# A change to a kernel

A Trainium2 kernel in raw Bass. Each change is traced through the code before it is run; then its result is given, and at the end why.

## The inputs

From the reference program:

~~~python
kernel_name = 'mk_conv_preact_d4_conv_nchw16_r4_534e66'
~~~

The reference program's inputs, by name, type and shape:

~~~text
x: float32 [8, 16, 32, 32]
L0_conv_W: float32 [4, 4, 48, 48, 3, 3]
L0_conv_b: float32 [4, 4, 48]
L1_conv_K: float32 [3, 3, 16, 16]
L3_conv_W: float32 [4, 4, 48, 48, 3, 3]
L3_conv_b: float32 [4, 4, 48]
~~~

## The kernel

This version passes the check below.

~~~python
from contextlib import ExitStack
import numpy as np
import concourse.bass as bass
from concourse import mybir
F32 = mybir.dt.float32
F16 = mybir.dt.float16
ALU = mybir.AluOpType
ACT = mybir.ActivationFunctionType
AX = mybir.AxisListType
COLS, ROWS = 4, 4
N_GRID = COLS * ROWS
C = 16
RIGHT, UP, DOWN = range(3)
IMAGES, SIDE = 8, 32
HALVES = 2
NI = IMAGES // HALVES
PAIRS = SIDE // 2
PITCH = SIDE + 2
STORED = PAIRS + 1
PIX = PAIRS * SIDE
Q = 2 * C
TAPS = 6
W_SCALE = 256.0
GN_EPS = 1e-05
BANKS = 8
T_RING = 4
W_RING = 6
RAW_RING = 3
COPIED_BY = {
    (0, 0): ("dve", "dve", "act"),
    (0, 1): ("dve", "act", "sp"),
    (0, 2): ("dve", "act", "sp"),
    (3, 0): ("dve", ("act", "act", "dve", "dve")),
    (3, 1): ("dve", ("act", "act", "dve", "dve")),
    (3, 2): ("dve", ("act", "act", "dve", "dve")),
}
ENTRY_SHARE = 3
NOT_PACKED = ((1, 0), (1, 1), (3, 1), (3, 2))
COPIED_COLS = (0, COLS - 1)
ORDER = sorted(((c, r) for c in range(COLS) for r in range(ROWS)), key=lambda cr: (2 * cr[0] + cr[1], cr[0]))
def streams_in(c, r):
    if c == 0:
        return [DOWN]
    return [RIGHT] + [UP] * (r < ROWS - 1) + [DOWN] * (r > 0)
def streams_out(c, r):
    if c == COLS - 1:
        return [RIGHT] if r == ROWS - 1 else [DOWN]
    return [RIGHT] + [UP] * (r > 0) + [DOWN] * (r < ROWS - 1)
def copied(c, r):
    return [DOWN] if c in COPIED_COLS and DOWN in streams_out(c, r) else []
def copied_by(c, r, n, t):
    who = COPIED_BY[c, r][n]
    return who if isinstance(who, str) else who[t]
def target(c, r, stream):
    return {RIGHT: (c + 1, r), UP: (c + 1, r - 1), DOWN: (c, r + 1)}[stream]
ONE, TWO, TWO_PACKED, THREE, THREE_PACKED = range(5)
def scheme(c, r):
    plain = (c, r) in NOT_PACKED
    return {1: ONE, 2: TWO if plain else TWO_PACKED, 3: THREE if plain else THREE_PACKED}[len(streams_in(c, r))]
def places(c, r, stream):
    ins = streams_in(c, r)
    i = ins.index(stream)
    if len(ins) == 1:
        return [(0, 0, 0), (1, 1, 0), (0, 2, 0)]
    if len(ins) == 2:
        return [(0, i, 0), (1, 2 + i, 0)]
    return [(0, i, 0), (1, i, 1)]
def products(how):
    def taps(rows, plane, first):
        return [(rows, plane, tap % 2, tap // 2, first + tap) for tap in range(TAPS)]
    if how == ONE:
        return taps(3 * Q, 0, 0)
    if how == TWO:
        return taps(4 * Q, 0, 0) + taps(2 * Q, 0, TAPS)
    if how == TWO_PACKED:
        return taps(4 * Q, 0, 0) + [(4 * Q, 1, 0, dx, TAPS + dx) for dx in range(3)]
    if how == THREE:
        return taps(3 * Q, 0, 0) + taps(3 * Q, 1, 0) + taps(3 * Q, 0, TAPS)
    return taps(4 * Q, 0, 0) + [(3 * Q, 2, off, 0, 2 * TAPS + off) for off in range(2)] + taps(4 * Q, 1, TAPS)
WEIGHTS = {
    ONE: (3 * Q, TAPS, [(slice(2 * Q, 3 * Q), slice(0, TAPS), slice(0, TAPS))]),
    TWO: (4 * Q, TAPS, [(slice(0, 2 * Q), slice(0, TAPS), slice(TAPS, 2 * TAPS))]),
    TWO_PACKED: (4 * Q, TAPS, [(slice(2 * Q * off, 2 * Q * off + 2 * Q), slice(off, TAPS, 2), slice(TAPS, TAPS + 3))
                               for off in range(2)]),
    THREE: (3 * Q, TAPS, [(slice(0, 3 * Q), slice(0, TAPS), slice(TAPS, 2 * TAPS))]),
    THREE_PACKED: (4 * Q, 2 * TAPS + 2, [(slice(3 * Q, 4 * Q), slice(0, 2 * TAPS), slice(0, 2 * TAPS)),
                                         (slice(0, 3 * Q), slice(2 * TAPS, 2 * TAPS + 2), slice(2 * TAPS, 2 * TAPS + 2))]),
}
BLOCKS = 2 * TAPS + 2
TILES = {1: 4, 2: 2, 3: 1}
PACK_BANK = 0
PACK_FAR = 4
PACK_EARLY = 2
CONV = (-1, -1)
SETS = [("L0", c, r) for c, r in ORDER] + [("L1",) + CONV] + [("L3", c, r) for c, r in ORDER]
def set_shape(s):
    if s[0] == "L1":
        return 1, 1
    return len(streams_in(*s[1:])), len(streams_out(*s[1:]))
def scheme_of(s):
    return ONE if s[0] == "L1" else scheme(*s[1:])
def banks_of(n_out):
    return NI // TILES[n_out]
BUSY_N = 256
GROUPS = {(0, 0): 1, (0, 1): 1, (0, 2): 2}
NORM_BUSY = (10, 0, 10)
CONV_BUSY = (0, 0)
GATES_BUSY = 0
ENTRY_BUSY = (28, 0)
CELL_BUSY = {(3, 2, 0): 14, (3, 2, 1): 2, (3, 3, 0): 2, (3, 3, 1): 10}
BOTH = None
def program_order():
    first, second = ([("cell", i, b) for i in range(n, n + N_GRID) for b in range(HALVES)] for n in (0, N_GRID + 1))
    return ([("norm", 0, BOTH)] + first + [("norm", 1, BOTH)] + [("conv", N_GRID, b) for b in range(HALVES)] +
            [("norm", 2, BOTH), ("gates", 2, BOTH), ("norm", 3, BOTH)] + second)
def jobs_of(st):
    return {"norm": 2, "gates": 1, "conv": 1}.get(st[0]) or banks_of(set_shape(SETS[st[1]])[1])
def build(nc, x, weights, biases, consts, out):
    with ExitStack() as ctx:
        def sb(name, shape, dt):
            return ctx.enter_context(nc.sbuf_tensor(name, shape, dt))
        def sem(name):
            return ctx.enter_context(nc.semaphore(name))
        res = sb("res", [128, HALVES, PIX], F32)
        inp = [[sb(f"inp{b}{r}", [128, NI, 2, STORED, PITCH], F16) for r in range(ROWS)] for b in range(HALVES)]
        cell_out = [[sb(f"cell_out{b}{k}", [128, NI, 2, STORED, PITCH], F16) for k in range(2)] for b in range(HALVES)]
        normed16 = [sb(f"normed16_{b}", [128, 2, STORED, PITCH], F16) for b in range(HALVES)]
        normed = sb("normed", [128, HALVES, PIX], F32)
        zeros = sb("zeros", [128, BUSY_N], F16)
        act_out = sb("act_out", [128, T_RING, PIX], F32)
        raw = sb("raw", [128, RAW_RING, BLOCKS * 3 * Q], F32)
        w16 = sb("w16", [128, W_RING, BLOCKS * 3 * Q], F16)
        shifts = {(b, r): sb(f"shifts{b}{r}", [3 * Q, NI, STORED, SIDE], F16) for b in range(HALVES) for r in range(1, ROWS - 1)}
        bias = sb("bias", [128, 2 * COLS * ROWS], F32)
        const = sb("const", [128, 257], F32)
        averager, partner, row_mask = const[:, 0:128], const[:, 128:256], const[:, 256:257]
        stat6 = sb("stat6", [128, HALVES, 6], F32)
        own = sb("own", [128, HALVES, 2], F32)
        mean, offset, share, var4, root, inverse, better, scale = (
            sb(name, [128, HALVES], F32) for name in
            ("mean", "offset", "share", "var4", "root", "inverse", "better", "scale"))
        rowsum = sb("rowsum", [128, HALVES, SIDE], F32)
        prod = sb("prod", [128, HALVES, PIX], F32)
        gate = sb("gate", [128, HALVES, PAIRS], F32)
        bank = [ctx.enter_context(nc.psum_tensor(f"bank{i}", [128, PIX], F32)) for i in range(BANKS)]
        x_loaded = [sem(f"x_loaded{b}") for b in range(HALVES)]
        consts_loaded = sem("consts_loaded")
        raw_loaded = [sem(f"raw_loaded{i}") for i in range(RAW_RING)]
        raw_scaled = sem("raw_scaled")
        raw_high = sem("raw_high")
        low_step = sem("low_step")
        weights_ready = sem("weights_ready")
        zeroed = sem("zeroed")
        zeros_ready = sem("zeros_ready")
        sums_ready = sem("sums_ready")
        act_bank_read = sem("act_bank_read")
        dve_bank_read = sem("dve_bank_read")
        high_done = sem("high_done")
        cell_written = sem("cell_written")
        dve_step = sem("dve_step")
        stat_ready = sem("stat_ready")
        var_ready = sem("var_ready")
        root_ready = sem("root_ready")
        rowsum_ready = sem("rowsum_ready")
        high_split = sem("high_split")
        low_split = sem("low_split")
        dve_shifted = sem("dve_shifted")
        act_shifted = sem("act_shifted")
        dve_entered = sem("dve_entered")
        act_entered = sem("act_entered")
        stored = sem("stored")
        dve_shift_done = sem("dve_shift_done")
        act_shift_done = sem("act_shift_done")
        packed_early = sem("packed_early")
        packed = sem("packed")
        dve_moved = sem("dve_moved")
        act_moved = sem("act_moved")
        moved = {(b, r, s): sem(f"moved{b}_{r}_{s}") for b in range(HALVES) for r in range(ROWS) for s in range(3)}
        program = program_order()
        order = [(st, k) for st in program for k in range(jobs_of(st))]
        jobs = {st: [j for j, (o, _) in enumerate(order) if o == st] for st in program}
        emptied, counts = {}, {act_bank_read: 0, dve_bank_read: 0}
        for st in program:
            signal = act_bank_read if st[0] == "cell" else dve_bank_read
            for j in jobs[st]:
                counts[signal] += 1
                emptied[j] = (signal, counts[signal])
        norms = [st for st in program if st[0] == "norm"]
        feeds = {0: 0, 1: N_GRID, 3: N_GRID + 1}
        entries = [(i, b) for i in feeds.values() for b in range(HALVES)]
        halves = {b: [st for st in program if st[0] == "cell" and st[2] == b] for b in range(HALVES)}
        def moves(st):
            _, i, b = st
            _, c, r = SETS[i]
            outs = streams_out(c, r)
            tiles = TILES[len(outs)]
            source = cell_out[b][cell_no[st] % 2]
            each = NI // tiles
            found = []
            for s in sorted(outs, reverse=True):
                g = outs.index(s)
                tc, tr = target(c, r, s)
                if tc == COLS:
                    continue
                together = len(streams_in(tc, tr)) == 3
                for n, (part, quad, plane) in enumerate(places(tc, tr, s)[:1 if together else None]):
                    parts, planes = (slice(0, 2),) * 2 if together else (slice(part, part + 1), slice(plane, plane + 1))
                    for t in range(tiles):
                        if s in copied(c, r) and copied_by(c, r, n, t) != "sp":
                            continue
                        for par in range(2):
                            p = 128 // tiles * t + Q * g + C * par
                            d = Q * quad + C * par
                            found.append((moved[b, tr, s], source[p:p + C, 0:each, parts, 0:PAIRS],
                                          inp[b][tr][d:d + C, t * each:t * each + each, planes, par:par + PAIRS]))
            return found
        def copies(st, engine, k):
            _, i, b = st
            _, c, r = SETS[i]
            outs = streams_out(c, r)
            tiles = TILES[len(outs)]
            each = NI // tiles
            source = cell_out[b][cell_no[st] % 2]
            found = []
            for s in copied(c, r):
                tc, tr = target(c, r, s)
                for n, (part, quad, plane) in enumerate(places(tc, tr, s)):
                    for t in range(tiles):
                        if copied_by(c, r, n, t) != engine:
                            continue
                        p = 128 // tiles * t + Q * outs.index(s)
                        first = k + 1 - min(group_of(st), each)
                        to = inp[b][tr][:, t * each + first:t * each + k + 1, plane]
                        found.append(((to[Q * quad:Q * quad + Q, :, 1:STORED], source[p:p + Q, first:k + 1, part, 0:PAIRS]),
                                      (to[Q * quad:Q * quad + C], source[p:p + C, first:k + 1, part])))
            return found
        def group_of(st):
            return GROUPS.get(SETS[st[1]][1:], NI)
        copiers = {"dve": (dve_shift_done, dve_moved), "act": (act_shift_done, act_moved)}
        cells = [st for st in program if st[0] == "cell"]
        cell_no = {st: n for b in range(HALVES) for n, st in enumerate(halves[b])}
        packing = [st for st in cells if scheme(*SETS[st[1]][1:]) in (TWO_PACKED, THREE_PACKED)]
        packed_at = {}
        for st in packing:
            n, (_, c, r) = program.index(st), SETS[st[1]]
            def newest(streams):
                sources = [{RIGHT: (c - 1, r), UP: (c - 1, r + 1), DOWN: (c, r - 1)}[s] for s in streams]
                return max(m for m, o in enumerate(program[:n])
                           if o[0] == "cell" and o[2] == st[2] and SETS[o[1]][1:] in sources)
            ins = streams_in(c, r)
            if len(ins) == 3:
                at = program[max(n - PACK_EARLY, newest(ins[:2]) + 2)]
                packed_at.setdefault((at, 0), []).append(("early", st))
                ins = ins[2:]
            near = newest(ins) > n - PACK_FAR
            at = program[n - (1 if near else 2)]
            soon = DOWN in ins and DOWN in copied(c, r - 1)
            packed_at.setdefault((at, 0 if soon else min(PACK_BANK, len(jobs[at]) - 1) + 1), []).append(("late", st))
        places_of = sorted(packed_at, key=lambda a: (program.index(a[0]), a[1]))
        late = [st for place in places_of for which, st in packed_at[place] if which == "late"]
        early = [st for place in places_of for which, st in packed_at[place] if which == "early"]
        pack_no = {st: n + 1 for n, st in enumerate(late)}
        early_no = {st: n + 1 for n, st in enumerate(early)}
        copying = [st for st in cells if copied(*SETS[st[1]][1:])]
        copied_before = {st: sum(len(jobs[o]) for o in copying[:n]) for n, st in enumerate(copying)}
        totals = {}
        arrivals, left, copied_from = {}, {}, {}
        for st in cells:
            _, i, b = st
            _, c, r = SETS[i]
            if (c, r) != (0, 0):
                for s in streams_in(c, r):
                    arrivals[st, s] = []
                    if r and s in copied(c, r - 1) and s == DOWN:
                        if (b, r, s) in totals:
                            arrivals[st, s].append((moved[b, r, s], totals[b, r, s]))
                        above = next(o for o in halves[b] if SETS[o[1]] == (SETS[i][0], c, r - 1))
                        copied_from[st, s] = above
                        arrivals[st, s] += [(done, copied_before[above] + len(jobs[above])) for _, done in copiers.values()]
                    else:
                        arrivals[st, s].append((moved[b, r, s], totals[b, r, s]))
            for s in streams_out(c, r):
                tc, tr = target(c, r, s)
                n = len([m for m in moves(st) if m[0] is moved[b, tr, s]]) if tc < COLS else 0
                if n:
                    totals[b, tr, s] = totals.get((b, tr, s), 0) + 16 * n
                    left.setdefault(st, []).append((moved[b, tr, s], totals[b, tr, s]))
            if st in copied_before:
                left.setdefault(st, []).extend((done, copied_before[st] + len(jobs[st])) for _, done in copiers.values())
        def written(st):
            return emptied[jobs[st][-1]][1]
        block = ctx.enter_context(nc.Block())
        @block.sync
        def _(sp):
            def load_weights(i):
                rows, blocks, _ = WEIGHTS[scheme_of(SETS[i])]
                width = blocks * set_shape(SETS[i])[1] * Q
                if i >= RAW_RING:
                    sp.wait_ge(weights_ready, i - RAW_RING + 1)
                sp.dma_start(raw[0:rows, i % RAW_RING, 0:width], weights[i, 0:rows, 0:width]).then_inc(
                    raw_loaded[i % RAW_RING], 16)
            for b in range(HALVES):
                sp.dma_start(res[:, b, :], x[b]).then_inc(x_loaded[b], 16)
            sp.dma_start(const[:, :], consts).then_inc(consts_loaded, 16)
            sp.dma_start(bias[:, :], biases).then_inc(consts_loaded, 16)
            for i in range(RAW_RING):
                load_weights(i)
            ahead = RAW_RING
            for st in cells:
                sp.wait_ge(cell_written, written(st))
                for signal, source, to in moves(st):
                    sp.dma_start(to, source).then_inc(signal, 16)
                while st[2] == 0 and ahead < len(SETS) and ahead <= st[1] + RAW_RING:
                    load_weights(ahead)
                    ahead += 1
            for b in range(HALVES):
                sp.dma_start(out[b], res[:, b, :]).then_inc(stored, 16)
            sp.wait_ge(stored, 16 * HALVES)
        @block.gpsimd
        def _(pool):
            pool.memset(zeros[:, :], 0.0).then_inc(zeros_ready, 1)
            for b in range(HALVES):
                last = pool.memset(normed16[b][:, :, :, :], 0.0)
            last.then_inc(zeroed, 1)
            for b in range(HALVES):
                for r in range(ROWS):
                    pool.memset(inp[b][r][:, :, 0, 0:STORED:PAIRS, :], 0.0)
                    last = pool.memset(inp[b][r][:, :, 1, 0:STORED:PAIRS, :], 0.0)
            last.then_inc(zeroed, 1)
            n_lows = 0
            for i, s in enumerate(SETS):
                rows, blocks, lows = WEIGHTS[scheme_of(s)]
                m = set_shape(s)[1] * Q
                width = blocks * m
                slot = i % W_RING
                f = raw[0:rows, i % RAW_RING, 0:width]
                pool.wait_ge(raw_loaded[i % RAW_RING], 16 * (i // RAW_RING + 1))
                if i >= W_RING:
                    kind = "conv" if SETS[i - W_RING][0] == "L1" else "cell"
                    pool.wait_ge(sums_ready, jobs[kind, i - W_RING, HALVES - 1][-1] + 1)
                if i == 1:
                    pool.wait_ge(zeroed, 3)
                if i:
                    pool.wait_ge(weights_ready, i)
                pool.tensor_scalar(f, f, W_SCALE, None, ALU.mult).then_inc(raw_scaled, 1)
                pool.wait_ge(raw_scaled, i + 1)
                pool.tensor_copy(w16[0:rows, slot, 0:width], f).then_inc(raw_high, 1)
                pool.wait_ge(raw_high, i + 1)
                f, w = (v.rearrange("p (k m) -> p k m", m=m) for v in (raw[:, i % RAW_RING, 0:blocks * m],
                                                                       w16[:, slot, 0:BLOCKS * m]))
                for n, (lanes, loaded, to) in enumerate(lows):
                    if n:
                        n_lows += 1
                        low.then_inc(low_step, 1)
                        pool.wait_ge(low_step, n_lows)
                    low = pool.tensor_tensor(w[lanes, to], f[lanes, loaded], w[lanes, loaded], ALU.subtract)
                low.then_inc(weights_ready, 1)
                if i == 0:
                    pool.wait_ge(weights_ready, 1)
                    for b in range(HALVES):
                        for k in range(2):
                            for part in range(2):
                                pool.memset(cell_out[b][k][:, :, part, :, 0:PITCH:PITCH - 1], 0.0)
                                last = pool.memset(cell_out[b][k][:, :, part, PAIRS, 1:1 + SIDE], 0.0)
                    last.then_inc(zeroed, 1)
        @block.tensor
        def _(pe):
            def conv(st, k):
                _, i, b = st
                n_in, n_out = set_shape(SETS[i])
                m, tiles = n_out * Q, TILES[n_out]
                r = 0 if st[0] == "conv" else SETS[i][2]
                steps = products(scheme_of(SETS[i]))
                j = jobs[st][k]
                for n, (rows, plane, off, dx, block_no) in enumerate(steps):
                    if k == 0 and st in pack_no and plane == 1 and steps[n - 1][1] != 1:
                        pe.wait_ge(packed, pack_no[st])
                    for t in range(tiles):
                        p, image = 128 // tiles * t, t * len(jobs[st]) + k
                        source = shifts[b, r][0:rows, image] if plane == 2 else inp[b][r][0:rows, image, plane]
                        last = pe.matmul(bank[j % BANKS][p:p + m, :],
                                         w16[0:rows, i % W_RING, block_no * m:block_no * m + m],
                                         source[:, off:off + PAIRS, dx:dx + SIDE],
                                         start=n == 0, stop=n == len(steps) - 1)
                last.then_inc(sums_ready, 1)
            def still_missing(st, s, k):
                if (st, s) not in copied_from:
                    return 0
                n = len(jobs[copied_from[st, s]])
                group = min(group_of(copied_from[st, s]), n)
                needed = max(image % n for image in range(k, NI, len(jobs[st])))
                return n - group * (needed // group + 1)
            def keep_busy(j, n):
                for _ in range(n):
                    pe.matmul(bank[j % BANKS][:, 0:BUSY_N], zeros[:, 0:128], zeros[:, :], start=True, stop=True)
            pe.wait_ge(zeros_ready, 1)
            for j, (st, k) in enumerate(order):
                kind, i, b = st
                if j >= BANKS:
                    pe.wait_ge(*emptied[j - BANKS])
                if kind == "norm":
                    keep_busy(j, NORM_BUSY[0 if i == 0 else 1 if k == 0 else 2])
                elif kind == "gates":
                    keep_busy(j, GATES_BUSY)
                elif kind == "conv":
                    keep_busy(j, CONV_BUSY[b])
                elif k == 0 and (i, b) in entries:
                    keep_busy(j, ENTRY_BUSY[b])
                elif k == 0:
                    keep_busy(j, CELL_BUSY.get((SETS[i][1], SETS[i][2], b), 0))
                if j == 0:
                    pe.wait_ge(consts_loaded, 32)
                if kind == "norm":
                    pe.wait_ge(stat_ready, 2 * i + k + 1)
                    pe.matmul(bank[j % BANKS][:, 0:HALVES], averager, share[:, :] if k else own[:, :, 0],
                              start=True, stop=True).then_inc(sums_ready, 1)
                elif kind == "gates":
                    pe.wait_ge(rowsum_ready, 1)
                    pe.matmul(bank[j % BANKS][:, 0:HALVES * SIDE], partner, rowsum[:, :, :].rearrange("p b x -> p (b x)"),
                              start=True, stop=True).then_inc(sums_ready, 1)
                else:
                    if k == 0:
                        pe.wait_ge(zeroed, 2)
                        pe.wait_ge(weights_ready, i + 1)
                    if (i, b) not in entries:
                        for s in streams_in(*SETS[i][1:]):
                            for signal, count in arrivals[st, s] if k == 0 or (st, s) in copied_from else []:
                                if signal is not moved[b, SETS[i][2], s]:
                                    count -= still_missing(st, s, k)
                                pe.wait_ge(signal, count)
                        if k == 0:
                            if st in early_no:
                                pe.wait_ge(packed_early, early_no[st])
                    if (i, b) in entries:
                        n = NI * entries.index((i, b)) + TILES[set_shape(SETS[i])[1]] * (k + 1)
                        pe.wait_ge(dve_entered, n)
                        pe.wait_ge(act_entered, n)
                    conv(st, k)
        def enter(eng, copy, i, b, shifted, entered):
            n = entries.index((i, b))
            tiles = TILES[set_shape(SETS[i])[1]]
            images = [t * (NI // tiles) + k for k in range(NI // tiles) for t in range(tiles)]
            def shares(j):
                on_act = images.index(j) < ENTRY_SHARE
                if shifted is act_shifted:
                    return [(0, 2)] * on_act
                return [(0, 0), (1, 1)] + [(0, 2)] * (not on_act)
            for k in range(0, NI, tiles):
                for j in images[k:k + tiles]:
                    for part, quad in shares(j):
                        last = copy(inp[b][0][Q * quad:Q * quad + Q, j, 0, 1:STORED, :],
                                    normed16[b][Q * j:Q * j + Q, part, 0:PAIRS, :])
                last.then_inc(shifted, tiles)
                eng.wait_ge(shifted, NI * n + k + tiles)
                for j in images[k:k + tiles]:
                    for part, quad in shares(j):
                        last = copy(inp[b][0][Q * quad:Q * quad + C, j, 0, :, :],
                                    normed16[b][Q * j:Q * j + C, part, :, :])
                last.then_inc(entered, tiles)
        def copier(eng, copy, name):
            shift_done, done = copiers[name]
            def shift(st, k):
                if st in copied_before and (k + 1) % min(group_of(st), len(jobs[st])) == 0:
                    eng.wait_ge(cell_written, emptied[jobs[st][k]][1])
                    for (to, source), _ in copies(st, name, k):
                        last = copy(to, source)
                    last.then_inc(shift_done, min(group_of(st), len(jobs[st])))
            def even_rows(st, k):
                if st in copied_before and (k + 1) % min(group_of(st), len(jobs[st])) == 0:
                    eng.wait_ge(shift_done, copied_before[st] + k + 1)
                    for _, (to, source) in copies(st, name, k):
                        last = copy(to, source)
                    last.then_inc(done, min(group_of(st), len(jobs[st])))
            return shift, even_rows
        @block.scalar
        def _(act):
            shift, even_rows = copier(act, act.copy, "act")
            act.wait_ge(consts_loaded, 32)
            act.wait_ge(zeroed, 2)
            n = 0
            for st in program:
                kind, i, b = st
                if kind == "norm":
                    act.wait_ge(var_ready, i + 1)
                    act.activation(root[:, :], var4[:, :], ACT.Sqrt).then_inc(root_ready, 1)
                    if i in feeds:
                        for b in range(HALVES):
                            act.wait_ge(high_split, entries.index((feeds[i], b)) + 1)
                            enter(act, act.copy, feeds[i], b, act_shifted, act_entered)
                elif kind == "cell":
                    _, c, r = SETS[i]
                    p = 3 * Q if set_shape(SETS[i])[1] == 3 else 128
                    col = (0 if i < N_GRID else N_GRID) + c * ROWS + r
                    for k, j in enumerate(jobs[st]):
                        act.wait_ge(sums_ready, j + 1)
                        if n >= T_RING:
                            act.wait_ge(cell_written, n - T_RING + 1)
                        act.activation(act_out[0:p, n % T_RING, :], bank[j % BANKS][0:p, :], ACT.Relu,
                                       bias=bias[0:p, col:col + 1], scale=1.0 / W_SCALE).then_inc(act_bank_read, 1)
                        n += 1
                        if k > 1:
                            even_rows(st, k - 2)
                        if k:
                            shift(st, k - 1)
                    if k:
                        even_rows(st, k - 1)
                    shift(st, k)
                    even_rows(st, k)
        @block.vector
        def _(dve):
            done = [0]
            def step(ins):
                done[0] += 1
                ins.then_inc(dve_step, 1)
                dve.wait_ge(dve_step, done[0])
            def norm(st):
                n = st[1]
                mean_job, var_job = jobs[st]
                for b in range(HALVES):
                    if n == 0:
                        dve.wait_ge(x_loaded[b], 16)
                    last = dve.bn_stats(stat6[:, b, :], res[:, b, :])
                step(last)
                for b in range(HALVES):
                    last = dve.bn_aggr(own[:, b, :], stat6[:, b, :])
                last.then_inc(stat_ready, 1)
                dve.wait_ge(sums_ready, mean_job + 1)
                dve.tensor_copy(mean[:, :], bank[mean_job % BANKS][:, 0:HALVES])
                dve.tensor_tensor(offset[:, :], own[:, :, 0], bank[mean_job % BANKS][:, 0:HALVES],
                                  ALU.subtract).then_inc(dve_bank_read, 1)
                dve.wait_ge(dve_bank_read, emptied[mean_job][1])
                for b in range(HALVES):
                    last = dve.scalar_tensor_tensor(share[:, b:b + 1], offset[:, b:b + 1], offset[:, b:b + 1],
                                                    own[:, b, 1:2], ALU.mult, ALU.add)
                last.then_inc(stat_ready, 1)
                dve.wait_ge(sums_ready, var_job + 1)
                dve.tensor_scalar(var4[:, :], bank[var_job % BANKS][:, 0:HALVES], GN_EPS, 0.25,
                                  ALU.add, ALU.mult).then_inc(dve_bank_read, 1)
                dve.wait_ge(dve_bank_read, emptied[var_job][1])
                dve.sem_inc(var_ready, 1)
                dve.wait_ge(root_ready, n + 1)
                step(dve.reciprocal(inverse[:, :], root[:, :]))
                for b in range(HALVES):
                    last = dve.scalar_tensor_tensor(better[:, b:b + 1], var4[:, b:b + 1], inverse[:, b:b + 1],
                                                    root[:, b:b + 1], ALU.mult, ALU.add)
                step(last)
                step(dve.reciprocal(scale[:, :], better[:, :]))
                for b in range(HALVES):
                    ins = dve.tensor_scalar(normed[:, b, :], res[:, b, :], mean[:, b:b + 1], scale[:, b:b + 1],
                                            ALU.subtract, ALU.mult)
                    if n in feeds:
                        step(ins)
                        split(n, b)
                if n not in feeds:
                    step(ins)
            def split(n, b):
                e = entries.index((feeds[n], b)) + 1
                t = normed[:, b, :].rearrange("p (a x) -> p a x", a=PAIRS)
                high = normed16[b][:, 0, 0:PAIRS, 1:1 + SIDE]
                dve.wait_ge(zeroed, 2)
                dve.tensor_copy(high, t).then_inc(high_split, 1)
                dve.wait_ge(high_split, e)
                dve.tensor_tensor(normed16[b][:, 1, 0:PAIRS, 1:1 + SIDE], t, high, ALU.subtract).then_inc(low_split, 1)
                dve.wait_ge(low_split, e)
                enter(dve, dve.tensor_copy, feeds[n], b, dve_shifted, dve_entered)
            def conv_add(st):
                b, j = st[2], jobs[st][0]
                y = bank[j % BANKS][:, :].rearrange("p (a x) -> p a x", a=PAIRS)
                r = res[:, b, :].rearrange("p (a x) -> p a x", a=PAIRS)
                dve.wait_ge(sums_ready, j + 1)
                step(dve.scalar_tensor_tensor(r[:, 0:PAIRS - 1, 0:SIDE - 1], y[:, 0:PAIRS - 1, 0:SIDE - 1],
                                              1.0 / W_SCALE, r[:, 0:PAIRS - 1, 0:SIDE - 1], ALU.mult, ALU.add))
                dve.scalar_tensor_tensor(r[:, PAIRS - 1, 0:SIDE - 1], y[:, PAIRS - 1, 0:SIDE - 1], row_mask,
                                         r[:, PAIRS - 1, 0:SIDE - 1], ALU.mult, ALU.add).then_inc(dve_bank_read, 1)
                dve.wait_ge(dve_bank_read, emptied[j][1])
            def gates(st):
                j = jobs[st][0]
                t, pr = ([v[:, b, :].rearrange("p (a x) -> p a x", a=PAIRS) for b in range(HALVES)]
                         for v in (normed, prod))
                for b in range(HALVES):
                    last = dve.tensor_reduce(rowsum[:, b, :], t[b].rearrange("p a x -> p x a"), AX.X, ALU.add)
                last.then_inc(rowsum_ready, 1)
                dve.wait_ge(sums_ready, j + 1)
                for b in range(HALVES):
                    total = bank[j % BANKS][:, b * SIDE:b * SIDE + SIDE].unsqueeze(1).broadcast_to([128, PAIRS, SIDE])
                    last = dve.tensor_tensor(pr[b], t[b], total, ALU.mult)
                last.then_inc(dve_bank_read, 1)
                dve.wait_ge(dve_bank_read, emptied[j][1])
                for b in range(HALVES):
                    last = dve.tensor_reduce(gate[:, b, :], pr[b], AX.X, ALU.add)
                step(last)
                for b in range(HALVES):
                    dots = gate[:, b, :].unsqueeze(2).broadcast_to([128, PAIRS, SIDE])
                    last = dve.scalar_tensor_tensor(pr[b], dots, 0.0, t[b], ALU.is_gt, ALU.mult)
                step(last)
                for b in range(HALVES):
                    last = dve.tensor_tensor(res[:, b, :], res[:, b, :], prod[:, b, :], ALU.add)
                step(last)
            def pack(at, bank_no):
                for which, st in packed_at.get((at, bank_no), []):
                    _, i, b = st
                    r = SETS[i][2]
                    to = inp[b][r]
                    ins = streams_in(*SETS[i][1:])
                    waits = ins[:2] if which == "early" else ins[-1:] if len(ins) == 3 else ins
                    for s in waits:
                        for signal, count in arrivals[st, s]:
                            dve.wait_ge(signal, count)
                    if which == "early":
                        for dx in range(3):
                            dve.tensor_copy(shifts[b, r][Q * dx:Q * dx + Q], to[0:Q, :, 0, :, dx:dx + SIDE])
                        dve.tensor_copy(to[3 * Q:4 * Q, :, 0], to[Q:2 * Q, :, 0]).then_inc(packed_early, 1)
                    elif len(ins) == 3:
                        dve.tensor_copy(to[3 * Q:4 * Q, :, 1], to[2 * Q:3 * Q, :, 0]).then_inc(packed, 1)
                    else:
                        for off in range(2):
                            last = dve.tensor_copy(to[2 * Q * off:2 * Q * off + 2 * Q, :, 1, 0:PAIRS],
                                                   to[0:2 * Q, :, 0, off:off + PAIRS])
                        last.then_inc(packed, 1)
            def cell(st):
                _, i, b = st
                last_cell = SETS[i][1:] == (COLS - 1, ROWS - 1)
                p = 3 * Q if set_shape(SETS[i])[1] == 3 else 128
                n = cell_no[st]
                if n >= 2:
                    for signal, count in left.get(halves[b][n - 2], []):
                        dve.wait_ge(signal, count)
                if n < 2:
                    dve.wait_ge(zeroed, 3)
                for k, j in enumerate(jobs[st]):
                    pack(st, k)
                    m = emptied[j][1] - 1
                    t = act_out[0:p, m % T_RING, :]
                    dve.wait_ge(act_bank_read, m + 1)
                    if last_cell:
                        dve.tensor_tensor(res[:, b, :], res[:, b, :], t, ALU.add).then_inc(cell_written, 1)
                        dve.wait_ge(cell_written, m + 1)
                    else:
                        t = t.rearrange("p (a x) -> p a x", a=PAIRS)
                        high = cell_out[b][n % 2][0:p, k, 0, 0:PAIRS, 1:1 + SIDE]
                        low = cell_out[b][n % 2][0:p, k, 1, 0:PAIRS, 1:1 + SIDE]
                        dve.tensor_copy(high, t).then_inc(high_done, 1)
                        highs[0] += 1
                        if k:
                            shift(st, k - 1)
                        dve.wait_ge(high_done, highs[0])
                        dve.tensor_tensor(low, t, high, ALU.subtract).then_inc(cell_written, 1)
                    if k:
                        even_rows(st, k - 1)
                shift(st, k)
                pack(st, len(jobs[st]))
                even_rows(st, k)
            highs = [0]
            shift, even_rows = copier(dve, dve.tensor_copy, "dve")
            for st in program:
                if st[0] == "norm":
                    norm(st)
                elif st[0] == "gates":
                    gates(st)
                elif st[0] == "conv":
                    conv_add(st)
                else:
                    cell(st)
    return nc
def to_lanes(x):
    v = x.reshape(HALVES, NI, C, PAIRS, 2, SIDE).transpose(0, 1, 4, 2, 3, 5)
    return np.ascontiguousarray(v.reshape(HALVES, 128, PIX))
def from_lanes(v):
    v = v.reshape(HALVES, NI, 2, C, PAIRS, SIDE).transpose(0, 1, 3, 4, 2, 5)
    return np.ascontiguousarray(v.reshape(IMAGES, C, SIDE, SIDE))
def weight_set(w, outs, how):
    n_in = w.shape[1] // C
    v = np.zeros((n_in, 2, C, 3, 2, len(outs), 2, C), w.dtype)
    for g, o in enumerate(outs):
        part = w[o * C:o * C + C].reshape(C, n_in, C, 3, 3)
        for off in range(2):
            for p_in in range(2):
                for p_out in range(2):
                    ky = 2 * off - p_in - p_out + 1
                    if 0 <= ky < 3:
                        v[:, p_in, :, :, off, g, p_out, :] = part[:, :, :, ky, :].transpose(1, 2, 3, 0)
    m = len(outs) * Q
    v = v.reshape(n_in * Q, TAPS * m)
    if how == THREE_PACKED:
        a = np.concatenate([v, v[Q:2 * Q]])
        b = np.concatenate([v, v[2 * Q:3 * Q]])
        shifts = v[0:Q].reshape(Q, 3, 2 * m).transpose(1, 0, 2).reshape(3 * Q, 2 * m)
        c = np.concatenate([shifts, np.zeros((Q, 2 * m), w.dtype)])
        return np.concatenate([a, b, c], axis=1)
    return np.concatenate([v] * {ONE: 3, TWO: 2, TWO_PACKED: 2, THREE: 1}[how])
def kernel(x, L0_conv_W, L0_conv_b, L1_conv_K, L3_conv_W, L3_conv_b):
    import concourse.bacc as bacc
    from concourse.bass_utils import run_bass_kernel_spmd
    x, k1 = np.asarray(x), np.asarray(L1_conv_K)
    grids = {"L0": (np.asarray(L0_conv_W), np.asarray(L0_conv_b)), "L3": (np.asarray(L3_conv_W), np.asarray(L3_conv_b))}
    weights = np.zeros((len(SETS), 128, BLOCKS * 3 * Q), np.float32)
    biases = np.zeros((128, 2 * N_GRID), np.float32)
    for i, (layer, c, r) in enumerate(SETS):
        n_in, n_out = set_shape(SETS[i])
        if layer == "L1":
            w = k1.reshape(C, 3, 3, C).transpose(3, 0, 1, 2)
            outs = [0]
        else:
            outs = streams_out(c, r)
            w = grids[layer][0][c, r][:, :n_in * C]
            lanes = np.stack([grids[layer][1][c, r].reshape(3, C)[o] for o in outs])
            lanes = np.repeat(lanes[:, None], 2, axis=1).reshape(-1)
            lanes = np.tile(lanes, TILES[n_out])
            biases[:len(lanes), (0 if layer == "L0" else N_GRID) + c * ROWS + r] = lanes
        v = weight_set(w, outs, scheme_of(SETS[i]))
        weights[i, :v.shape[0], :v.shape[1]] = v
    lane = np.arange(128)
    image, parity, channel = lane // Q, lane // C % 2, lane % C
    same_image = image[:, None] == image[None, :]
    same_group = same_image & (channel[:, None] // 2 == channel[None, :] // 2)
    partners = same_image & (channel[:, None] % 8 == channel[None, :] % 8) & (channel[:, None] != channel[None, :])
    consts = np.zeros((128, 257), np.float32)
    consts[:, 0:128] = np.where(same_group, 0.25, 0.0)
    consts[:, 128:256] = np.where(partners, 1.0, 0.0)
    consts[:, 256] = np.where(parity == 0, 1.0 / W_SCALE, 0.0)
    arrays = {"x_in": to_lanes(x), "weights_in": weights, "biases_in": biases, "consts_in": consts}
    nc = bacc.Bacc("TRN2", target_bir_lowering=False, num_devices=1)
    args = [nc.dram_tensor(n, a.shape, F32, kind="ExternalInput").ap() for n, a in arrays.items()]
    out = nc.dram_tensor("x_out", (HALVES, 128, PIX), F32, kind="ExternalOutput").ap()
    build(nc, *args, out)
    result = run_bass_kernel_spmd(nc, [arrays], core_ids=[0])
    return from_lanes(result.results[0]["x_out"])
~~~

## The check

Each version is built for the chip and then run in the instruction-level simulator with its race detector on. The run must end, and the outputs must be finite and agree with the reference within bounds. A version can fail by a data race, a semaphore race, a deadlock, NaN or inf, wrong values, a read of memory that it has not written, or a refusal by the build. The simulator fills memory that was never written with NaN and refuses most reads of bytes that still belong to an earlier tile. The race detector takes semaphore waits and drains, with what follows from them, as order. Queue order serves between TensorE's matmuls and transposes, except in the row-tile case below; on another engine it does not order a compute instruction's write after an earlier compute instruction's read, whatever the distance. It also counts as data races, when nothing orders them, two engines on one PSUM bank and 32-partition quadrant, reads included; two matmuls from different row tiles of one tiling mode into one bank and quadrant; and two Pool instructions in which different Q7 cores both read or both write the same 16 partitions, the cores being counted from each operand's start partition. A wait on an engine's compute instruction covers its earlier compute instructions. Most reads of SBUF or PSUM bytes last written under another tensor's name are refused, padding included.

## Change 1, to the kernel above

~~~diff
--- before.py
+++ after.py
@@ -34,6 +34,8 @@
     (3, 1): ("dve", ("act", "act", "dve", "dve")),
     (3, 2): ("dve", ("act", "act", "dve", "dve")),
 }
+ACT_SHIFTS = {}
+ACT_SHIFTS_AHEAD = 4
 ENTRY_SHARE = 3
 NOT_PACKED = ((1, 0), (1, 1), (3, 1), (3, 2))
 COPIED_COLS = (0, COLS - 1)
@@ -111,10 +113,11 @@
 BOTH = None
 def program_order():
     first, second = ([("cell", i, b) for i in range(n, n + N_GRID) for b in range(HALVES)] for n in (0, N_GRID + 1))
-    return ([("norm", 0, BOTH)] + first + [("norm", 1, BOTH)] + [("conv", N_GRID, b) for b in range(HALVES)] +
-            [("norm", 2, BOTH), ("gates", 2, BOTH), ("norm", 3, BOTH)] + second)
+    return ([("stats", 0, 0), ("stats", 0, 1), ("norm", 0, BOTH)] + first[:-1] + [("stats", 1, 0), first[-1]] +
+            [("stats", 1, 1), ("norm", 1, BOTH), ("conv", N_GRID, 0), ("stats", 2, 0), ("conv", N_GRID, 1)] +
+            [("stats", 2, 1), ("norm", 2, BOTH), ("gates", 2, BOTH), ("norm", 3, BOTH)] + second)
 def jobs_of(st):
-    return {"norm": 2, "gates": 1, "conv": 1}.get(st[0]) or banks_of(set_shape(SETS[st[1]])[1])
+    return {"norm": 2, "gates": 1, "conv": 1, "stats": 0}[st[0]] if st[0] != "cell" else banks_of(set_shape(SETS[st[1]])[1])
 def build(nc, x, weights, biases, consts, out):
     with ExitStack() as ctx:
         def sb(name, shape, dt):
@@ -162,6 +165,7 @@
         var_ready = sem("var_ready")
         root_ready = sem("root_ready")
         rowsum_ready = sem("rowsum_ready")
+        gated = sem("gated")
         high_split = sem("high_split")
         low_split = sem("low_split")
         dve_shifted = sem("dve_shifted")
@@ -172,6 +176,7 @@
         dve_shift_done = sem("dve_shift_done")
         act_shift_done = sem("act_shift_done")
         packed_early = sem("packed_early")
+        act_shifts = sem("act_shifts")
         packed = sem("packed")
         dve_moved = sem("dve_moved")
         act_moved = sem("act_moved")
@@ -237,28 +242,29 @@
         def group_of(st):
             return GROUPS.get(SETS[st[1]][1:], NI)
         copiers = {"dve": (dve_shift_done, dve_moved), "act": (act_shift_done, act_moved)}
+        cell_no = {st: n for b in range(HALVES) for n, st in enumerate(halves[b])}
         cells = [st for st in program if st[0] == "cell"]
-        cell_no = {st: n for b in range(HALVES) for n, st in enumerate(halves[b])}
         packing = [st for st in cells if scheme(*SETS[st[1]][1:]) in (TWO_PACKED, THREE_PACKED)]
         packed_at = {}
         for st in packing:
-            n, (_, c, r) = program.index(st), SETS[st[1]]
+            n, (_, c, r) = cells.index(st), SETS[st[1]]
             def newest(streams):
                 sources = [{RIGHT: (c - 1, r), UP: (c - 1, r + 1), DOWN: (c, r - 1)}[s] for s in streams]
-                return max(m for m, o in enumerate(program[:n])
-                           if o[0] == "cell" and o[2] == st[2] and SETS[o[1]][1:] in sources)
+                return max(m for m, o in enumerate(cells[:n])
+                           if o[2] == st[2] and SETS[o[1]][1:] in sources)
             ins = streams_in(c, r)
             if len(ins) == 3:
-                at = program[max(n - PACK_EARLY, newest(ins[:2]) + 2)]
+                at = cells[max(n - PACK_EARLY, newest(ins[:2]) + 2)]
                 packed_at.setdefault((at, 0), []).append(("early", st))
                 ins = ins[2:]
             near = newest(ins) > n - PACK_FAR
-            at = program[n - (1 if near else 2)]
+            at = cells[n - (1 if near else 2)]
             soon = DOWN in ins and DOWN in copied(c, r - 1)
             packed_at.setdefault((at, 0 if soon else min(PACK_BANK, len(jobs[at]) - 1) + 1), []).append(("late", st))
         places_of = sorted(packed_at, key=lambda a: (program.index(a[0]), a[1]))
         late = [st for place in places_of for which, st in packed_at[place] if which == "late"]
         early = [st for place in places_of for which, st in packed_at[place] if which == "early"]
+        shifted_on_act = [st for st in program if st in early and SETS[st[1]][1:] in ACT_SHIFTS]
         pack_no = {st: n + 1 for n, st in enumerate(late)}
         early_no = {st: n + 1 for n, st in enumerate(early)}
         copying = [st for st in cells if copied(*SETS[st[1]][1:])]
@@ -431,6 +437,8 @@
                         if k == 0:
                             if st in early_no:
                                 pe.wait_ge(packed_early, early_no[st])
+                            if st in shifted_on_act:
+                                pe.wait_ge(act_shifts, shifted_on_act.index(st) + 1)
                     if (i, b) in entries:
                         n = NI * entries.index((i, b)) + TILES[set_shape(SETS[i])[1]] * (k + 1)
                         pe.wait_ge(dve_entered, n)
@@ -474,6 +482,16 @@
             return shift, even_rows
         @block.scalar
         def _(act):
+            def make_shifts(at):
+                for st in shifted_on_act:
+                    if cells.index(st) - ACT_SHIFTS_AHEAD == cells.index(at):
+                        _, i, b = st
+                        r = SETS[i][2]
+                        for signal, count in arrivals[st, RIGHT]:
+                            act.wait_ge(signal, count)
+                        for dx in range(ACT_SHIFTS[SETS[i][1:]]):
+                            last = act.copy(shifts[b, r][Q * dx:Q * dx + Q], inp[b][r][0:Q, :, 0, :, dx:dx + SIDE])
+                        last.then_inc(act_shifts, 1)
             shift, even_rows = copier(act, act.copy, "act")
             act.wait_ge(consts_loaded, 32)
             act.wait_ge(zeroed, 2)
@@ -488,6 +506,7 @@
                             act.wait_ge(high_split, entries.index((feeds[i], b)) + 1)
                             enter(act, act.copy, feeds[i], b, act_shifted, act_entered)
                 elif kind == "cell":
+                    make_shifts(st)
                     _, c, r = SETS[i]
                     p = 3 * Q if set_shape(SETS[i])[1] == 3 else 128
                     col = (0 if i < N_GRID else N_GRID) + c * ROWS + r
@@ -513,14 +532,16 @@
                 done[0] += 1
                 ins.then_inc(dve_step, 1)
                 dve.wait_ge(dve_step, done[0])
+            last_stats = [None]
+            def stats(st):
+                _, n, b = st
+                if n == 0:
+                    dve.wait_ge(x_loaded[b], 16)
+                last_stats[0] = dve.bn_stats(stat6[:, b, :], res[:, b, :])
             def norm(st):
                 n = st[1]
                 mean_job, var_job = jobs[st]
-                for b in range(HALVES):
-                    if n == 0:
-                        dve.wait_ge(x_loaded[b], 16)
-                    last = dve.bn_stats(stat6[:, b, :], res[:, b, :])
-                step(last)
+                step(last_stats[0])
                 for b in range(HALVES):
                     last = dve.bn_aggr(own[:, b, :], stat6[:, b, :])
                 last.then_inc(stat_ready, 1)
@@ -594,8 +615,10 @@
                     last = dve.scalar_tensor_tensor(pr[b], dots, 0.0, t[b], ALU.is_gt, ALU.mult)
                 step(last)
                 for b in range(HALVES):
-                    last = dve.tensor_tensor(res[:, b, :], res[:, b, :], prod[:, b, :], ALU.add)
-                step(last)
+                    dve.tensor_tensor(res[:, b, :], res[:, b, :], prod[:, b, :], ALU.add).then_inc(gated, 1)
+                for b in range(HALVES):
+                    dve.wait_ge(gated, b + 1)
+                    stats(("stats", 3, b))
             def pack(at, bank_no):
                 for which, st in packed_at.get((at, bank_no), []):
                     _, i, b = st
@@ -607,7 +630,7 @@
                         for signal, count in arrivals[st, s]:
                             dve.wait_ge(signal, count)
                     if which == "early":
-                        for dx in range(3):
+                        for dx in range(ACT_SHIFTS.get(SETS[i][1:], 0), 3):
                             dve.tensor_copy(shifts[b, r][Q * dx:Q * dx + Q], to[0:Q, :, 0, :, dx:dx + SIDE])
                         dve.tensor_copy(to[3 * Q:4 * Q, :, 0], to[Q:2 * Q, :, 0]).then_inc(packed_early, 1)
                     elif len(ins) == 3:
@@ -653,7 +676,9 @@
             highs = [0]
             shift, even_rows = copier(dve, dve.tensor_copy, "dve")
             for st in program:
-                if st[0] == "norm":
+                if st[0] == "stats":
+                    stats(st)
+                elif st[0] == "norm":
                     norm(st)
                 elif st[0] == "gates":
                     gates(st)
~~~

### Trace

1. The diff, in order.
   - Constants `ACT_SHIFTS = {}` and `ACT_SHIFTS_AHEAD = 4` are added.
   - `program_order` gains "stats" entries around norms 0, 1 and 2; `jobs_of` gives them 0.
   - Semaphores `gated` and `act_shifts` are added.
   - `cell_no` moves up a line. Packing positions index `cells` instead of `program`. `shifted_on_act` is added.
   - PE gains a wait on `act_shifts`. Scalar gains `make_shifts`, touching `shifts` and `inp`.
   - Vector gains `stats`. `norm` loses its `bn_stats` loop and `x_loaded` waits.
   - `gates` incs `gated` on the two `res` adds, waits on it, and takes norm 3's statistics.
   - `pack` starts `dx` at `ACT_SHIFTS.get(..., 0)`. The dispatch gains a stats branch.

2. Job numbering. `order` runs `for k in range(jobs_of(st))`. A stats entry gives `range(0)`, so it contributes no job. `jobs[("stats", 1, 0)]` is an empty list, and the `emptied` loop adds nothing to `dve_bank_read`. Norm keeps 2 jobs, gates 1, conv 1, and cells still take `banks_of`. `first[:-1] + [stats] + first[-1]` keeps the cell order (15,0), (15,1). Bank numbers `j % BANKS` and all `sums_ready` counts are therefore unchanged. Scalar walks `program` with branches for "norm" and "cell" only, so it skips stats; PE walks `order` and never sees them.

3. Does norm 0 still wait for its load? `stats(("stats", 0, 0))` does `dve.wait_ge(x_loaded[b], 16)` before reading `res[:, 0, :]`, and (0,1) does the same for half 1. Both precede norm 0 on the same engine, so the removed waits have moved with their reads.

4. Is `step(last_stats[0])` attached to the newest Vector instruction? Before norm 0 the last entry is stats(0,1); before norm 1 it is stats(1,1); before norm 2 it is stats(2,1). For norm 3, gates ends with `stats(("stats", 3, 1))`. In every case no Vector instruction lies between, and that `bn_stats` carries no other increment. `done[0]` rises with the increment, and the following wait precedes `bn_aggr`. This wait covers earlier Vector instructions too, so `stat6[:, 0, :]` from stats(1,0), issued before the whole of cell (15,1), is also complete.

5. Could stats(1,0) read `res[:, 0, :]` before cell (15,0) has written it? That cell is (3,3), with one output, `TILES` 4 and `banks_of` 1, so it has one job. Its add has `.then_inc(cell_written, 1)` followed by `dve.wait_ge(cell_written, m + 1)`. The write is complete before `stats` issues. The Trainium skill's VectorE page warns that the pipeline flush does not make a same-engine read after write safe; here a semaphore wait supplies the order. Cell (15,1) then writes only `res[:, 1, :]`, disjoint from the read. stats(1,1) follows that cell's own wait.

6. stats(2,0) sits between the convs. `conv_add` for half 0 steps its first write, then puts `dve_bank_read` on the second and waits for `emptied[j][1]`. Both pieces of `res[:, 0, :]` have landed. Conv half 1 writes `res[:, 1, :]` only, whose earlier readers, `bn_stats` (1,1) and norm 1's `tensor_scalar`, are behind steps. stats(2,1) follows that conv's wait. This closes.

7. Overwriting `stat6`: stats(1,0) writes it after norm 0's `bn_aggr` read it. That `bn_aggr` incs `stat_ready`, PE waits `2 * i + k + 1` before the mean matmul, and Vector waits `sums_ready` for that job. The read is thus ordered before the later write. The same chain holds from norm 1 to stats(2,0), and from norm 2 to stats(3,b).

8. Gates. The two adds raise `gated` to 1 and 2. The loop waits 1, reads half 0, waits 2, reads half 1. Can the wait for 1 be met by the wrong increment? Both are from Vector instructions, and the Trainium skill's PSUM page calls that queue strict FIFO; the first increment belongs to half 0. There is one gates stage, so totals end at 2 and nothing hangs. The removed `step(last)` protected norm 3's reads of `res`; waits on 1 and 2 now do so. The adds also read `prod`, stepped before. Norm 3 writes `normed`, whose last readers, the `is_gt` instructions, are behind their own `step`.

9. `res` write after read: the adds of gates write halves read by `bn_stats` (2,b) and norm 2's `tensor_scalar`; `if n not in feeds: step(ins)` covers norm 2, and its opening step covers the statistics. The next `res` writers after stats(3,b) are final cells, far behind norm 3's opening step.

10. Packing positions. Does `cells.index` alter a placement? The first packed cell is (1,2), seventh in `ORDER`, at cells index 12 and 13, and 44 and 45 in the second grid. Its looks back are at most `PACK_EARLY` = 2 or 2 for "late", all inside the same grid. `newest` takes the latest source of the same half, also in this grid. Differences inside a grid equal the old ones, as stats between (15,0) and (15,1) is not counted. For the last one, (3,3) half 1 at n = 31, `at` is `cells[30]` or `cells[29]`, as before. It is always a cell, so `pack` is called for it; had `program.index` remained, `n - 1` could have named a stats entry. Sorting by `program.index` keeps relative order, so `pack_no` and `early_no` hold.

11. `cell_no` needs only `halves`, defined earlier. It is in place before `moves` and `copies` are called.

12. Does `act_shifts` leave a wait unmet? `ACT_SHIFTS` is empty, so `shifted_on_act` is empty; PE's condition is never true and `make_shifts` loops over nothing. `last` there is never touched unset. `ACT_SHIFTS.get(..., 0)` gives `range(0, 3)`, all three shifts on Vector as before, so every row of `shifts` is still written. An idle semaphore costs only its slot; with 24 `moved` and some forty others the count is far below 256.

13. Dispatch: "stats" is tested first, so such entries do not fall to `cell`. In `jobs_of` the dictionary covers every non-cell kind, so no KeyError arises. SBUF and PSUM allocations do not grow.

14. Weighing: nothing found fails. The riskiest new access is `bn_stats` of `res[:, b, :]` straight after the two gate adds, closed by `dve.wait_ge(gated, b + 1)`. Next is the early stats(1,0), closed by the last cell's `cell_written` wait and norm 1's `step(last_stats[0])`. Statistics are computed from the same finished data, so values should agree. The forecast is a pass.

Verdict before the run: it passes the check (chance of passing: 96 in 100).

### Result

The version passed the check.

## Why change 1 passed

A near version deadlocked:

~~~text
DeadlockException: Deadlock detected!
simulate(): machine quiescent with 38 timeline(s) still parked — deadlock:
  core 0 I-2750: parked on SemWait { wait: SyncWait { sync_type: semaphore, id: 134, ant_name: Some("packed"), wait_mode: sem_ge_imm, wait_value: Some(16), wait_reg: None }, receive_overhead_ns: 29 }
  core 0 I-351: parked on SemWait { wait: SyncWait { sync_type: semaphore, id: 116, ant_name: Some("cell_written"), wait_mode: sem_ge_imm, wait_value: Some(80), wait_reg: None }, receive_overhead_ns: 0 }
[cut]
~~~

From that version to this one:

~~~diff
--- before.py
+++ after.py
@@ -243,21 +243,21 @@
             return GROUPS.get(SETS[st[1]][1:], NI)
         copiers = {"dve": (dve_shift_done, dve_moved), "act": (act_shift_done, act_moved)}
+        cell_no = {st: n for b in range(HALVES) for n, st in enumerate(halves[b])}
         cells = [st for st in program if st[0] == "cell"]
-        cell_no = {st: n for b in range(HALVES) for n, st in enumerate(halves[b])}
         packing = [st for st in cells if scheme(*SETS[st[1]][1:]) in (TWO_PACKED, THREE_PACKED)]
         packed_at = {}
         for st in packing:
-            n, (_, c, r) = program.index(st), SETS[st[1]]
+            n, (_, c, r) = cells.index(st), SETS[st[1]]
             def newest(streams):
                 sources = [{RIGHT: (c - 1, r), UP: (c - 1, r + 1), DOWN: (c, r - 1)}[s] for s in streams]
-                return max(m for m, o in enumerate(program[:n])
-                           if o[0] == "cell" and o[2] == st[2] and SETS[o[1]][1:] in sources)
+                return max(m for m, o in enumerate(cells[:n])
+                           if o[2] == st[2] and SETS[o[1]][1:] in sources)
             ins = streams_in(c, r)
             if len(ins) == 3:
-                at = program[max(n - PACK_EARLY, newest(ins[:2]) + 2)]
+                at = cells[max(n - PACK_EARLY, newest(ins[:2]) + 2)]
                 packed_at.setdefault((at, 0), []).append(("early", st))
                 ins = ins[2:]
             near = newest(ins) > n - PACK_FAR
-            at = program[n - (1 if near else 2)]
+            at = cells[n - (1 if near else 2)]
             soon = DOWN in ins and DOWN in copied(c, r - 1)
             packed_at.setdefault((at, 0 if soon else min(PACK_BANK, len(jobs[at]) - 1) + 1), []).append(("late", st))
@@ -485,5 +485,5 @@
             def make_shifts(at):
                 for st in shifted_on_act:
-                    if program.index(st) - ACT_SHIFTS_AHEAD == program.index(at):
+                    if cells.index(st) - ACT_SHIFTS_AHEAD == cells.index(at):
                         _, i, b = st
                         r = SETS[i][2]
~~~

The delicate place is where packing work is hung on another stage. `pack(st, k)` is called only inside `cell`, so a place in `packed_at` is served only if its stage is a cell. The change puts `("stats", 1, 0)` between `first[-2]` and `first[-1]`, the two halves of cell (3,3).

Cell (3,3) half 1 has its newest source, (3,2) half 1, two cells back, so `near` is true. The near version took `n` from `program.index(st)`: there the source lies three entries back, still `near`, and `program[n - 1]` is the stats entry. That late pack was never issued, while `pack_no` still counted it.

Eight cells per grid are packed, over two halves: 16. The missing pack is number 16, the value PE's `pe.wait_ge(packed, pack_no[st])` is parked on. The first grid writes 40 jobs per half, so `cell_written` 80 is the count of the last cell of half 1; that second wait is likely SP's for the same cell.

Here `cells.index(st)` and `cells[n - (1 if near else 2)]` give `cells[30]`, a cell that calls `pack`. The rule comes from the code: every counted increment needs a stage that issues it. In the kernel before the change, `program[n - 1]` was always a cell here, as only cells lay between. A chip run of either version: not run.

The trace in hindsight. The forecast was right. Step 10 decided it: it put (3,3) half 1 at n = 31, found `at` to be a cell, and noted that with `program.index` kept, `n - 1` could have named a stats entry. The near run confirms exactly that. Recounted: cells index 12 and 13, 44 and 45, the 24 `moved` semaphores and the single job of (3,3) all agree. Step 10 left `cells[30]` or `cells[29]` open; `near` makes it `cells[30]`. The result settles, for the simulator, the doubts about early `bn_stats` reads and the waits on `gated`. No step rested on left-out lines.

To carry over. When a change inserts a new kind of stage into a list that other code indexes by distance, check that each stage so chosen still runs the code that issues the work and increment counted for it.
